# A change to a kernel

A Trainium2 kernel in raw Bass. Each change is traced through the code before it is run; then its result is given, and at the end why.

## The inputs

From the reference program:

~~~python
kernel_name = 'mk_prb_d1_jaxref_r8_fd708a'
_drawn_inputs = setup_inputs
def setup_inputs(seed: int=0):
    np.random.seed(seed)
    _w = jnp.asarray
    def _L0_attn_setup():
        import jax, jax.numpy as jnp
        import numpy as np
        N_HEADS = 16
        LOCAL_WINDOW = 64
        ROPE_BASE = 10000.0
        def _rotate_half(x):
            x1 = x[..., 0::2]
            x2 = x[..., 1::2]
            return jnp.stack((-x2, x1), axis=-1).reshape(x.shape)
        def _rope_cache(T, hd, dtype):
            half = hd // 2
            inv_freq = 1.0 / ROPE_BASE ** (jnp.arange(half, dtype=dtype) / half)
            t = jnp.arange(T, dtype=dtype)
            freqs = t[:, None] * inv_freq[None, :]
            cos = jnp.repeat(jnp.cos(freqs), 2, axis=-1)
            sin = jnp.repeat(jnp.sin(freqs), 2, axis=-1)
            return (cos, sin)
        key = jax.random.key(seed)
        k1, k2, k3, k4 = jax.random.split(key, 4)
        B, T, C = (2, 256, 128)
        x = jax.random.normal(k1, (B, T, C), dtype=jnp.float32)
        Wqkv = jax.random.normal(k2, (3 * C, C), dtype=jnp.float32) * 0.02
        Wproj = jax.random.normal(k3, (C, C), dtype=jnp.float32) * 0.02
        bproj = jax.random.normal(k4, (C,), dtype=jnp.float32) * 0.02
        return {'x': x, 'Wqkv': Wqkv, 'Wproj': Wproj, 'bproj': bproj}
    _L0_attn_in = _L0_attn_setup()
    def _L0_ffn_setup():
        import jax, jax.numpy as jnp
        import numpy as np
        NUM_EXPERTS = 8
        TOP_K = 2
        D = 128
        H = 4 * D
        B, S = (4, 256)
        key = jax.random.key(seed)
        ks = jax.random.split(key, 8)
        s = 0.02
        return {'x': jax.random.normal(ks[0], (B, S, D), dtype=jnp.float32), 'gate_w': jax.random.normal(ks[1], (NUM_EXPERTS, D), dtype=jnp.float32) * s, 'gate_b': jnp.zeros((NUM_EXPERTS,), dtype=jnp.float32), 'w1': jax.random.normal(ks[2], (NUM_EXPERTS, D, H), dtype=jnp.float32) * s, 'b1': jnp.zeros((NUM_EXPERTS, H), dtype=jnp.float32), 'w2': jax.random.normal(ks[3], (NUM_EXPERTS, H, D), dtype=jnp.float32) * s, 'b2': jnp.zeros((NUM_EXPERTS, D), dtype=jnp.float32)}
    _L0_ffn_in = _L0_ffn_setup()
    _d = {'L0_attn_x': _L0_attn_in['x'], 'L0_attn_Wqkv': _L0_attn_in['Wqkv'], 'L0_attn_Wproj': _L0_attn_in['Wproj'], 'L0_attn_bproj': _L0_attn_in['bproj'], 'L0_ffn_gate_w': _L0_ffn_in['gate_w'], 'L0_ffn_gate_b': _L0_ffn_in['gate_b'], 'L0_ffn_w1': _L0_ffn_in['w1'], 'L0_ffn_b1': _L0_ffn_in['b1'], 'L0_ffn_w2': _L0_ffn_in['w2'], 'L0_ffn_b2': _L0_ffn_in['b2']}
    _x0 = _d['L0_attn_x']
    _d['L0_attn_x'] = jax.random.normal(jax.random.fold_in(jax.random.key(seed), 1), (32, 256, 128), dtype=_x0.dtype)
    del _x0
    return _d
def setup_inputs(seed=0):
    import zlib
    import numpy as np
    out = dict(_drawn_inputs(seed))
    spreads = {'L0_ffn_gate_b': (0.0, 0.1), 'L0_ffn_b1': (0.0, 0.48), 'L0_ffn_b2': (0.0, 0.1)}
    factors = {'L0_attn_Wqkv': 6.39, 'L0_attn_Wproj': 6.27, 'L0_attn_bproj': 2.773}
    for name, (base, spread) in spreads.items():
        noise = np.random.default_rng([zlib.crc32(name.encode()), seed]).standard_normal(out[name].shape)
        drawn = base * np.exp(spread * noise) if base else spread * noise
        out[name] = jnp.asarray(drawn.astype(out[name].dtype))
    for name, factor in factors.items():
        out[name] = (out[name] * factor).astype(out[name].dtype)
    return out
~~~

## The kernel

This version passes the check below. Parts that the changes do not touch are left out, as marked.

~~~python
import concourse.bass as bass
from concourse import mybir
from contextlib import ExitStack
NT = 64
NP = 32
NU = 4 * NP
NE = 8
SL = 256
NS = 64 + 7
CUT = 16
NW = 4
NV = 2
NQ = 4
GR = (0, 4, 8, 16, 32, 48, 64)
NG = len(GR) - 1
NZ = NS * SL // 1024
AHEAD = 10
FIRST = -21
def schedule():
    order = [("stats", 0), ("norm", 0), ("turn", 0), ("stats", 1), ("norm", 1), ("turn", 1)]
    first = ((), (("less_mid", 15), ("proj", -9)), (), ())
    middle = ((("rope", 20), ("out", -4), ("yT", -8), ("mid", 16)), (("add", 19), ("lo", 15), ("mget", 3)),
# ... lines 23 to 25 left out
    def put(stages, q):
        order.extend((what, (q + d) // 4) for what, d in stages[q % 4] if 0 <= (q + d) // 4 < NP)
    ready, fetched = list(range(NT)), []
    for q in range(FIRST, NU + 11):
# ... lines 30 to 42 left out
        if 0 <= q < NU:
# ... lines 44 to 62 left out
        if 3 <= j < 3 + 10:
            order.extend([("clear", m) for m in (2 * j - 6, 2 * j - 5) if m <= NZ])
        r = j - (2 * (NG - 2) + 1)
        if 0 <= r < 8:
            order.append(("route", r))
        if r == 7:
            for u in range(NT):
                order.extend([("scatter", u, 0), ("scatter", u, 1)])
        if q > 4 * CUT:
            if len(fetched) > 2 and 4 * (fetched[0] // 2) + 11 <= q:
                order.append(("combine", fetched.pop(0)))
            while ready and len(fetched) < 4:
                fetched.append(ready[0])
                order.append(("gather", ready.pop(0)))
    while fetched or ready:
        order.append(("combine", fetched.pop(0)))
        if ready:
            fetched.append(ready[0])
            order.append(("gather", ready.pop(0)))
    return order
def attention_moe_kernel(nc, x, wqkv, wproj, bproj, gate_w, gate_b, w1, b1, w2, b2, cf, cb, out):
    f32 = mybir.dt.float32
    bf16 = mybir.dt.bfloat16
    i32 = mybir.dt.int32
    ALU = mybir.AluOpType
    ACT = mybir.ActivationFunctionType
    AX = mybir.AxisListType
    P = 128
    F = 512
    NEG = -3.0e38
    EPS = 1e-5
    SCALE = 8.0 ** -0.5
    ORDER = schedule()
    SC0, ST0 = 4 * CUT + 1 + AHEAD, 4 * CUT + 1
    Dst = [nc.dram_tensor(f"stack_{i}", (2, 6, P, 256), bf16).ap() for i in range(3)]
    Md = nc.dram_tensor("maxima", (2, 3 * 32, P), bf16).ap()
    Xs = nc.dram_tensor("slots_x", (NS * SL, P), f32).ap()
    Ys = nc.dram_tensor("slots_y", (NS * SL, P), f32).ap()
    ctx = ExitStack()
    with ctx:
        def sb(name, shape, dt=f32):
            return ctx.enter_context(nc.sbuf_tensor(name, shape, dt))
        xr = sb("xr", [P, NT, P])
        xn = sb("xn", [P, NT, P])
# ... lines 107 to 112 left out
        cf_s = sb("cf_s", [P, 128 + 1024 + 8 + NS])
        cb_s = sb("cb_s", [P, 7 * 128], bf16)
        identf = cf_s[:, 0:128]
# ... lines 116 to 119 left out
        identb = cb_s[:, 0:128]
# ... lines 121 to 125 left out
        onesb = cb_s[:, 768:896]
        bst = sb("bst", [P, 4, 6])
        mv = sb("mv", [P, NT, 2])
        nw = sb("nw", [P, 2, NT])
        nb = sb("nb", [P, NT])
        rs = sb("rs", [P, NT])
# ... lines 132 to 135 left out
        QK = sb("QK", [P, NQ, 2, 8 * 256], bf16)
        V = sb("V", [P, NV, 3, 8, 48])
# ... lines 138 to 141 left out
        PT = sb("PT", [P, 2, 1024])
# ... lines 143 to 146 left out
        wv_ = xn[:, 0:8 * NW, :].rearrange("p (n a b) c -> p n a (b c)", n=NW, a=2)
        w1b, w2b = wv_[:, :, 0, :], wv_[:, :, 1, :]
        b1b = sb("b1b", [P, NW, 4])
        b2b = xn[:, 32:32 + NW, :]
        tmp = sb("tmp", [P, 4, F])
        xs = xn[:, 36:44, :].rearrange("p (n a) c -> p n a c", a=2)
        xsT = xn[:, 44:50, :].rearrange("p (n a) c -> p n (a c)", a=2)
        hb = sb("hb", [P, 2, 4, SL])
        yb = xn[:, 50:54, :].rearrange("p (n a) c -> p n a c", a=2)
        G = sb("G", [P, NT * NE])
        t1, t2, tot, inc_ = (tmp[:, i, :] for i in range(4))
        zer = hb[:, 0, :, :].rearrange("p a b -> p (a b)")
        oh1 = hb[:, 1, 0:2, :].rearrange("p a b -> p (a b)")
        oh2 = hb[:, 1, 2:4, :].rearrange("p a b -> p (a b)")
        cb_f = hb[:, 1, :, :].rearrange("p a b -> p (a b)")[:, 0:896]
# ... lines 162 to 164 left out
        ix = sb("ix", [P, NT])
        pe_ = sb("pe_", [P, NT])
        pw = sb("pw", [P, 2, NT])
        pof = sb("pof", [P, 2, NT])
        pos = sb("pos", [P, 2, NT], i32)
        c8 = sb("c8", [P, 6, NE])
        ones8 = sb("ones8", [P, NT])
        te = sb("te", [P, 2, NS])
        tei = sb("tei", [P, NS], i32)
        g1 = xn[:, 54:62, :].rearrange("p (n a) c -> p n a c", a=2)
        o1 = sb("o1", [P, 2, P])
        o2 = sb("o2", [P, 2, P])
        ps = ctx.enter_context(nc.psum_tensor("ps", [P, 8, 512], f32))
        def semaphore(name):
            return ctx.enter_context(nc.semaphore(name))
        d_c, d_k, d_z = (semaphore(n) for n in ("d_c", "d_k", "d_z"))
        d_x = [semaphore(f"d_x{g}") for g in range(NG)]
        d_sc = [semaphore(f"d_sc{i}") for i in range(2)]
        d_w = [semaphore(f"d_w{i}") for i in range(3)]
        d_r = [semaphore(f"d_r{i}") for i in range(NQ)]
        d_m = [semaphore(f"d_m{i}") for i in range(2)]
        d_v = [semaphore(f"d_v{i}") for i in range(2)]
        d_e = [semaphore(f"d_e{i}") for i in range(4)]
        d_ew = [semaphore(f"d_ew{i}") for i in range(NW)]
        d_ey = [semaphore(f"d_ey{i}") for i in range(2)]
        d_g = [semaphore(f"d_g{i}") for i in range(4)]
        d_o = [semaphore(f"d_o{i}") for i in range(2)]
        e_xt, e_gate, e_rt, e_qk, e_v, e_split, e_sc, e_mt, e_st = (semaphore("e_" + n) for n in (
            "xt", "gate", "route", "qk", "values", "split", "scores", "maxT", "scoresT"))
        e_pv, e_ot, e_yt, e_pr, e_xs, e_up, e_dn = (semaphore("e_" + n) for n in (
            "pv", "outT", "yT", "proj", "slotT", "up", "down"))
        v_init, v_bst, v_stat, v_nrm, v_xn, v_gate, v_rt, v_rs = (semaphore("v_" + n) for n in (
            "init", "bnstats", "stat", "norm", "xn", "gate", "route", "slots"))
        v_rb, v_rc, v_mx, v_ms, v_rd, v_ys, v_att = (semaphore("v_" + n) for n in (
            "rope_b", "rope", "max", "msplit", "recip", "y", "attention"))
        v_xs, v_y, v_c1, v_c2 = (semaphore("v_" + n) for n in ("slotT", "expert", "comb1", "comb2"))
        a_xn, a_xt, a_px, a_v, a_split, a_mt = (semaphore("a_" + n) for n in (
            "xn", "xnT", "gate_exp", "v", "split", "maxT"))
        a_exp, a_os, a_yt, a_gel = (semaphore("a_" + n) for n in ("exp", "out", "yT", "gelu"))
        p_init, p_cb, p_nrm, p_b = (semaphore("p_" + n) for n in ("init", "const", "norm", "bias"))
        block = ctx.enter_context(nc.Block())
        LOADS_C = 5 * 16
        LOADS_K = 3 * 16
        ROUTED_POS, ROUTED_TE = 26, 34
        PNRM = 14
        xv = x.rearrange("(t p) c -> p t c", p=P)
        zv = Xs[0:NZ * 1024, :].rearrange("(n p j) c -> n p (j c)", p=P, j=8)
        def xn_ready(u):
            return (v_xn, u + 1) if u < 8 else (a_xn, u - 7)
        def v3(t):
            return t[:].rearrange("p (t e) -> p t e", e=NE)
        def b64(ap):
            return ap.unsqueeze(1).broadcast_to((P, NT, NE))
        def b8(ap):
            return ap.unsqueeze(2).broadcast_to((P, NT, NE))
        def qk_rows(i, g, n, s, hh, c0, w):
            return QK[64 * g:64 * g + n, s, i, hh * 256 + c0:hh * 256 + c0 + w]
        @block.sync
        def _(e):
            for g in range(NG):
                e.dma_start(xr[:, GR[g]:GR[g + 1], :], xv[:, GR[g]:GR[g + 1], :]).then_inc(d_x[g], 16)
            for what, *a in ORDER:
# ... lines 227 to 238 left out
                elif what == "load":
# ... lines 240 to 242 left out
                    e.wait_ge(p_init, 4)
                    if b >= NQ:
                        e.wait_ge(e_st, 4 * (b - NQ) + 4)
                    for i in range(2):
                        Dv = Dst[b % 3][i].rearrange("s (d h) t -> (s d) (h t)", h=16)
# ... lines 248 to 250 left out
                elif what == "clear":
                    n = a[0]
                    rows = min(1024, NS * SL - n * 1024)
                    o = zv[n] if n < NZ else Xs[NZ * 1024:NS * SL, :].rearrange("(p j) c -> p (j c)", p=P)
                    e.wait_ge(v_init, 1)
                    e.dma_start(o, zer[:, 0:rows]).then_inc(d_z, 16)
                elif what == "eload":
                    i = a[0]
                    if i == 0:
                        e.wait_ge(d_sc[0], 16 * NT)
                        e.wait_ge(d_sc[1], 16 * NT)
                    if i >= 4:
                        e.wait_ge(e_xs, i - 3)
                    e.dma_start(xs[:, i % 4, :, :], Xs[i * SL:(i + 1) * SL, :].rearrange(
                        "(s p) c -> p s c", p=P)).then_inc(d_e[i % 4], 16)
                elif what == "wload":
# ... lines 267 to 279 left out
                    if i >= NW:
                        e.wait_ge(a_gel, 4 * (i - NW) + 4)
                    e.dma_start(b1b[:, s, :], b1[bass.ds(v, 1), :].rearrange("a (p c) -> p (a c)", c=4)).then_inc(
                        d_ew[s], 16)
                    if i >= NW:
                        e.wait_ge(v_y, i - NW + 1)
                    e.dma_start(b2b[:, s, :], b2[bass.ds(v, 1), :].broadcast_to((P, P))).then_inc(d_ew[s], 16)
                elif what == "down":
                    i = a[0]
                    e.wait_ge(v_y, i + 1)
                    e.dma_start(Ys[i * SL:(i + 1) * SL, :].rearrange("(s p) c -> p s c", p=P),
                                yb[:, i % 2, :, :]).then_inc(d_ey[i % 2], 16)
                elif what == "combine":
                    u = a[0]
                    e.wait_ge(v_c2, u + 1)
                    e.dma_start(out[u * P:(u + 1) * P, :], o2[:, u % 2, :]).then_inc(d_o[u % 2], 16)
            e.wait_ge(d_o[0], 16 * NT // 2)
            e.wait_ge(d_o[1], 16 * NT // 2)
        @block.tensor
        def _(e):
            b4, b5, b6, b7 = [], [], [], []
            for what, *a in ORDER:
                if what == "turn":
                    for u0 in range(GR[a[0]], GR[a[0] + 1], 4):
                        q = u0 // 4
                        B = 4 if q % 2 else 7
# ... lines 306 to 308 left out
                        for j in range(4):
                            e.wait_ge(*xn_ready(u0 + j))
                            k = e.transpose(ps[:, B, j * P:(j + 1) * P], xn[:, u0 + j, :], identf)
                        k.then_inc(e_xt, 1)
# ... lines 313 to 354 left out
                elif what in ("less_hi", "less_mid"):
                    b = a[0]
                    m = 0 if what == "less_hi" else 1
                    e.wait_ge(a_split, 3 * b + m + 1)
# ... lines 359 to 401 left out
                elif what == "scoresT":
# ... lines 403 to 407 left out
                    else:
                        e.wait_ge(v_gate, NG)
                        e.wait_ge(v_rt, 18)
                    if a[0] == ST0:
                        e.wait_ge(a_gel, 4 * NS)
                    for blk in range(2) if t == 0 else (None,):
                        for g in range(2):
# ... lines 415 to 477 left out
                elif what == "etr":
# ... lines 479 to 482 left out
                    for j in range(2):
                        k = e.transpose(ps[:, 7, j * P:(j + 1) * P], xs[:, i % 4, j, :], identf)
# ... lines 485 to 501 left out
                elif what == "down":
# ... lines 503 to 514 left out
                    if s:
                        b5 = [(v_y, i + 1)]
                    else:
                        b4 = [(v_y, i + 1)]
        @block.vector
        def _(e):
            nrm = 0
            e.memset(zer[:], 0.0).then_inc(v_init, 1)
            for what, *a in ORDER:
# ... lines 524 to 534 left out
                elif what == "norm":
# ... lines 536 to 561 left out
                    for u in range(u0, u1):
                        e.tensor_scalar(xn[:, u, :], xr[:, u, :], mv[:, u, 0:1], rs[:, u:u + 1], ALU.subtract,
                                        ALU.mult).then_inc(v_xn, 1)
                elif what == "gates":
                    g = a[0]
# ... lines 567 to 572 left out
                elif what == "route":
                    part = a[0]
                    if part == 0:
                        e.wait_ge(v_gate, NG)
                        e.wait_ge(p_cb, 1)
                        e.tensor_scalar(c8[:, 5, :], iota8, -8.0, None, ALU.add).then_inc(v_rt, 1)
                        e.reduce_max(m1[:], v3(G), AX.X).then_inc(v_rt, 1)
                        e.wait_ge(v_rt, 2)
                        e.tensor_tensor(v3(t1), v3(G), b8(m1[:]), ALU.is_equal).then_inc(v_rt, 1)
                        e.wait_ge(v_rt, 3)
                        e.scalar_tensor_tensor(out=v3(t1), in0=v3(t1), scalar=-8.0, in1=b64(iota8), op0=ALU.mult,
                                               op1=ALU.add).then_inc(v_rt, 1)
                    elif part == 1:
                        e.wait_ge(v_rt, 4)
                        e.tensor_reduce(ix[:], v3(t1), AX.X, ALU.min).then_inc(v_rt, 1)
                        e.wait_ge(v_rt, 5)
                        e.tensor_tensor(v3(oh1), b64(c8[:, 5, :]), b8(ix[:]), ALU.is_equal).then_inc(v_rt, 1)
# ... lines 590 to 608 left out
                    elif part == 4:
# ... lines 610 to 615 left out
                        e.wait_ge(v_rt, 16)
                        e.tensor_tensor(pw[:, 1, :], pe_[:], pw[:, 0, :], ALU.mult).then_inc(v_rt, 1)
                        e.wait_ge(e_rt, 2)
                        e.tensor_copy(tot[:], ps[:, 3, :]).then_inc(v_rt, 1)
                        e.wait_ge(v_rt, 18)
                        e.wait_ge(p_init, 5)
# ... lines 622 to 714 left out
                elif what == "residual":
                    b = a[0]
                    e.wait_ge(e_pr, b + 1)
                    e.tensor_tensor(xr[:, 2 * b:2 * b + 2, :], ps[:, 7, 256:512].rearrange("p (t c) -> p t c", t=2),
                                    xr[:, 2 * b:2 * b + 2, :], ALU.add).then_inc(v_att, 1)
                elif what == "etr":
                    i = a[0]
                    e.wait_ge(e_xs, i + 1)
                    if i >= 3:
                        e.wait_ge(e_up, 2 * (i - 3) + 2)
                    e.tensor_copy(xsT[:, i % 3, :], ps[:, 7, 0:SL]).then_inc(v_xs, 1)
                elif what == "down":
                    i = a[0]
                    s = i % 2
                    e.wait_ge(e_dn, i + 1)
                    e.wait_ge(p_b, i + 1)
                    if i >= 2:
                        e.wait_ge(d_ey[s], 16 * (i // 2))
                    e.tensor_tensor(yb[:, s, :, :], ps[:, 4 + s, 0:SL].rearrange("p (j d) -> p j d", j=2),
                                    b2b[:, i % NW, :].unsqueeze(1).broadcast_to((P, 2, P)), ALU.add).then_inc(v_y, 1)
                elif what == "combine":
                    u = a[0]
                    s = u % 2
                    e.wait_ge(d_g[u % 4], 32 * (u // 4 + 1))
                    e.wait_ge(v_att, u // 2 + 1)
                    if u >= 2:
                        e.wait_ge(v_c2, u - 1)
                    e.scalar_tensor_tensor(out=o1[:, s, :], in0=g1[:, u % 4, 0, :], scalar=pw[:, 0, u:u + 1],
                                           in1=xr[:, u, :], op0=ALU.mult, op1=ALU.add).then_inc(v_c1, 1)
                    e.wait_ge(v_c1, u + 1)
                    if u >= 2:
                        e.wait_ge(d_o[s], 16 * (u // 2))
                    e.scalar_tensor_tensor(out=o2[:, s, :], in0=g1[:, u % 4, 1, :], scalar=pw[:, 1, u:u + 1],
                                           in1=o1[:, s, :], op0=ALU.mult, op1=ALU.add).then_inc(v_c2, 1)
        @block.scalar
        def _(e):
# ... lines 751 to 757 left out
            for what, *a in ORDER:
                if what == "apply":
                    g = a[0]
                    e.wait_ge(p_nrm, PNRM * (g - 1))
                    for u in range(GR[g], GR[g + 1]):
                        e.activation(xn[:, u, :], xr[:, u, :], ACT.Identity, bias=nb[:, u:u + 1],
                                     scale=rs[:, u:u + 1]).then_inc(a_xn, 1)
                elif what == "turn":
                    for u0 in range(GR[a[0]], GR[a[0] + 1], 4):
# ... lines 767 to 839 left out
        def _(e):
            e.memset(V[:].rearrange("p a w n s -> p (a w n s)"), 0.0).then_inc(p_init, 1)
            e.wait_ge(p_init, 1)
            e.memset(V[:].rearrange("p a w n (c s) -> p (a w n) c s", s=16)[:, :, 0:3:2, 8:9], 1.0).then_inc(p_init, 1)
            e.wait_ge(p_init, 2)
            e.memset(QK[32:64, :, 1, :], 1.0).then_inc(p_init, 1)
            e.wait_ge(p_init, 3)
            e.memset(QK[96:128, :, 1, :], 1.0).then_inc(p_init, 1)
            e.wait_ge(p_init, 4)
            e.memset(ones8[:], 1.0).then_inc(p_init, 1)
            e.wait_ge(p_init, 5)
            e.wait_ge(d_k, LOADS_K)
            e.tensor_copy(cb_s[:], cb_f).then_inc(p_cb, 1)
            for what, *a in ORDER:
                if what == "norm" and a[0] >= 2:
# ... lines 855 to 870 left out
                    e.tensor_tensor(n1, n2, b_, ALU.mult).then_inc(p_nrm, 1)
                    e.wait_ge(p_nrm, k + 1)
                    e.tensor_scalar(n1, n1, -1.0, 0.0, ALU.mult, ALU.add).then_inc(p_nrm, 1)
                elif what == "scatter":
                    u, n = a
                    if u == 0:
                        e.wait_ge(v_rt, ROUTED_POS)
                        e.wait_ge(d_z, 16 * (NZ + 1))
                        e.wait_ge(v_xn, 8)
                    if u >= 8:
                        e.wait_ge(a_xn, u - 7)
                    e.indirect_dma_start(out=Xs, out_offset=bass.IndirectOffsetOnAxis(ap=pos[:, n, u:u + 1], axis=0),
                                         in_=xn[:, u, :], in_offset=None).then_inc(d_sc[n], 16)
                elif what == "wload":
                    i = a[0]
                    s = i % NW
                    e.wait_ge(d_ew[s], 64 * (i // NW + 1))
                    e.wait_ge(d_k, LOADS_K)
                    e.tensor_tensor(b2b[:, s, :], b2b[:, s, :], bp_s[:], ALU.add).then_inc(p_b, 1)
                elif what == "gather":
                    u = a[0]
                    if u == 0:
                        e.wait_ge(d_ey[0], 16 * ((NS + 1) // 2))
                        e.wait_ge(d_ey[1], 16 * (NS // 2))
                    if u >= 4:
                        e.wait_ge(v_c2, u - 3)
                    for n in range(2):
                        e.indirect_dma_start(out=g1[:, u % 4, n, :], out_offset=None, in_=Ys,
                                             in_offset=bass.IndirectOffsetOnAxis(ap=pos[:, n, u:u + 1], axis=0)
                                             ).then_inc(d_g[u % 4], 16)
def _constants():
    import numpy as np
    half = 4
    inv = (1.0 / np.float32(10000.0) ** (np.arange(half, dtype=np.float32) / np.float32(half))).astype(np.float32)
    fr = (np.arange(256, dtype=np.float32)[:, None] * inv[None, :]).astype(np.float32)
    cos, sin = np.cos(fr).astype(np.float32), np.sin(fr).astype(np.float32)
    d = np.arange(8)
    sign = np.where(d % 2 == 0, -1.0, 1.0).astype(np.float32)
    C = np.repeat(cos[:, d // 2], 16, axis=1)
    S = np.repeat(sin[:, d // 2] * sign, 16, axis=1)
    C = np.concatenate([C, C], 1).reshape(2, 128, 256).transpose(1, 0, 2).reshape(128, 512)
    S = np.concatenate([S, S], 1).reshape(2, 128, 256).transpose(1, 0, 2).reshape(128, 512)
    one = np.ones((128, 1), np.float32)
    cf = np.concatenate([np.eye(128, dtype=np.float32), C, S, one * np.arange(8, dtype=np.float32),
                         one * (256.0 * np.arange(71, dtype=np.float32))], 1)
    bad = -3.0e38
    r = np.arange(128)
    row, col = r[:, None] % 64, r[None, :] % 64
    behind = np.where(col < row, bad, 0.0)
    ahead = np.where(col > row, bad, 0.0)
    own = r[None, :] < 64
    win = np.where(own, behind, ahead)
    win0 = np.where(own, ahead, bad)
    up = (r[:, None] < r[None, :]).astype(np.float32)
    cb = np.concatenate([np.eye(128), -np.eye(128), row == col, win, win0, up, np.ones((128, 128))], 1).astype(np.float32)
    return np.ascontiguousarray(cf.astype(np.float32)), np.ascontiguousarray(cb)
def kernel(**inputs):
# ... lines 928 to 942 left out
    args = [nc.dram_tensor(k, a.shape, _mybir.dt.from_np(a.dtype), kind="ExternalInput").ap()
            for k, a in arrays.items()]
    o = nc.dram_tensor("out_0", (8192, 128), _mybir.dt.float32, kind="ExternalOutput").ap()
# ... lines 946 to 949 left out
~~~

## The check

Each version is built for the chip and then run in the instruction-level simulator with its race detector on. The run must end, and the outputs must be finite and agree with the reference within bounds. A version can fail by a data race, a semaphore race, a deadlock, NaN or inf, wrong values, a read of memory that it has not written, or a refusal by the build. The simulator fills memory that was never written with NaN and refuses most reads of bytes that still belong to an earlier tile.

## Change 1, to the kernel above

~~~diff
--- before.py
+++ after.py
@@ -7,13 +7,15 @@
 NE = 8
 SL = 256
 NS = 64 + 7
-CUT = 16
+CUT = 27
 NW = 4
 NV = 2
 NQ = 4
-GR = (0, 4, 8, 16, 32, 48, 64)
+GR = (0, 4, 8, 16, 24, 32, 40, 48, 56, 64)
 NG = len(GR) - 1
-NZ = NS * SL // 1024
+W = 132
+NZ = 22
+NF = 16
 AHEAD = 10
 FIRST = -21
 def schedule():
@@ -25,7 +27,8 @@
             (("load", 13), ("qk", 21), ("turn_y", -7), ("less_hi", 17)))
     def put(stages, q):
         order.extend((what, (q + d) // 4) for what, d in stages[q % 4] if 0 <= (q + d) // 4 < NP)
-    ready, fetched = list(range(NT)), []
+    moved, done = 0, 0
+    routed = 2 * (NG - 2) + 1 + 8 + FIRST
     for q in range(FIRST, NU + 11):
         j = q - FIRST
         if q == 4 * CUT + 1:
@@ -40,6 +43,7 @@
                 if i + 1 < NS:
                     order.append(("up", i + 1))
                 order.append(("down", i))
+            order.extend([("fetch", b) for b in range(NF)])
         if 0 <= q < NU:
             order.append(("scoresT", q))
         put(first, q)
@@ -60,25 +64,24 @@
                 order.append(("gates", g - 1))
             else:
                 order.extend([("gates", 0), ("gates", 1)])
-        if 3 <= j < 3 + 10:
-            order.extend([("clear", m) for m in (2 * j - 6, 2 * j - 5) if m <= NZ])
-        r = j - (2 * (NG - 2) + 1)
+        if 0 <= j < 11:
+            order.extend([("clear", 2 * j), ("clear", 2 * j + 1)])
+        r = q - routed + 8
         if 0 <= r < 8:
             order.append(("route", r))
-        if r == 7:
-            for u in range(NT):
-                order.extend([("scatter", u, 0), ("scatter", u, 1)])
-        if q > 4 * CUT:
-            if len(fetched) > 2 and 4 * (fetched[0] // 2) + 11 <= q:
-                order.append(("combine", fetched.pop(0)))
-            while ready and len(fetched) < 4:
-                fetched.append(ready[0])
-                order.append(("gather", ready.pop(0)))
-    while fetched or ready:
-        order.append(("combine", fetched.pop(0)))
-        if ready:
-            fetched.append(ready[0])
-            order.append(("gather", ready.pop(0)))
+        while moved < 2 * NT and moved * (4 * CUT - routed) < 2 * NT * (q - routed):
+            order.append(("scatter", moved // 2, moved % 2, q + AHEAD))
+            moved += 1
+        if q > 4 * CUT + 2:
+            for k in range(done, min(NP, 2 * (q - 4 * CUT - 2))):
+                order.append(("combine", k))
+                done = k + 1
+                if k + NF < NP:
+                    order.append(("fetch", k + NF))
+                if (CUT + k) % NP < CUT:
+                    order.append(("store", (CUT + k) % NP))
+            if (q - 10) % 4 == 0 and CUT <= (q - 10) // 4 < NP:
+                order.append(("store", (q - 10) // 4))
     return order
 def attention_moe_kernel(nc, x, wqkv, wproj, bproj, gate_w, gate_b, w1, b1, w2, b2, cf, cb, out):
     f32 = mybir.dt.float32
@@ -96,27 +99,29 @@
     SC0, ST0 = 4 * CUT + 1 + AHEAD, 4 * CUT + 1
     Dst = [nc.dram_tensor(f"stack_{i}", (2, 6, P, 256), bf16).ap() for i in range(3)]
     Md = nc.dram_tensor("maxima", (2, 3 * 32, P), bf16).ap()
-    Xs = nc.dram_tensor("slots_x", (NS * SL, P), f32).ap()
-    Ys = nc.dram_tensor("slots_y", (NS * SL, P), f32).ap()
+    Xs = nc.dram_tensor("slots_x", (NS * SL, W), f32).ap()
+    Ys = nc.dram_tensor("chosen_y", (2 * (NT * 128 + 1), P), f32).ap()
     ctx = ExitStack()
     with ctx:
         def sb(name, shape, dt=f32):
             return ctx.enter_context(nc.sbuf_tensor(name, shape, dt))
         xr = sb("xr", [P, NT, P])
-        xn = sb("xn", [P, NT, P])
+        xflat = sb("xn", [P, NT * W])
+        xn = xflat[:].rearrange("p (t c) -> p t c", c=W)
         xnT = sb("xnT", [P, NT * P])
         wq_s = sb("wq_s", [P, 384])
         wp_s = sb("wp_s", [P, P])
         gw_s = sb("gw_s", [P, NE])
         bp_s = sb("bp_s", [P, P])
         gb_s = sb("gb_s", [P, NE])
-        cf_s = sb("cf_s", [P, 128 + 1024 + 8 + NS])
+        cf_s = sb("cf_s", [P, 128 + 1024 + 8 + NS + NT])
         cb_s = sb("cb_s", [P, 7 * 128], bf16)
         identf = cf_s[:, 0:128]
         cosT = cf_s[:, 128:640]
         sinT = cf_s[:, 640:1152]
         iota8 = cf_s[:, 1152:1160]
         starts = cf_s[:, 1160:1160 + NS]
+        first_row = cf_s[:, 1160 + NS:1160 + NS + NT]
         identb = cb_s[:, 0:128]
         minus = cb_s[:, 128:256]
         unit = cb_s[:, 256:384]
@@ -144,15 +149,16 @@
         rd = sb("rd", [P, 32])
         ys = sb("ys", [P, 256])
         yT = sb("yT", [P, 256])
-        wv_ = xn[:, 0:8 * NW, :].rearrange("p (n a b) c -> p n a (b c)", n=NW, a=2)
+        wv_ = xflat[:, 0:1024 * NW].rearrange("p (n a c) -> p n a c", n=NW, a=2)
         w1b, w2b = wv_[:, :, 0, :], wv_[:, :, 1, :]
         b1b = sb("b1b", [P, NW, 4])
-        b2b = xn[:, 32:32 + NW, :]
+        b2b = xflat[:, 4096:4608].rearrange("p (n c) -> p n c", n=NW)
         tmp = sb("tmp", [P, 4, F])
-        xs = xn[:, 36:44, :].rearrange("p (n a) c -> p n a c", a=2)
-        xsT = xn[:, 44:50, :].rearrange("p (n a) c -> p n (a c)", a=2)
+        xs = xflat[:, 4608:4608 + 8 * W].rearrange("p (n a c) -> p n a c", n=4, a=2)
+        xsT = xflat[:, 5664:6432].rearrange("p (n c) -> p n c", n=3)
         hb = sb("hb", [P, 2, 4, SL])
-        yb = xn[:, 50:54, :].rearrange("p (n a) c -> p n a c", a=2)
+        yb = xflat[:, 6432:7456].rearrange("p (n a c) -> p n a c", n=4, a=2)
+        gy = xflat[:, 0:NF * 512].rearrange("p (n t a c) -> p n t a c", n=NF, t=2, a=2)
         G = sb("G", [P, NT * NE])
         t1, t2, tot, inc_ = (tmp[:, i, :] for i in range(4))
         zer = hb[:, 0, :, :].rearrange("p a b -> p (a b)")
@@ -171,9 +177,9 @@
         ones8 = sb("ones8", [P, NT])
         te = sb("te", [P, 2, NS])
         tei = sb("tei", [P, NS], i32)
-        g1 = xn[:, 54:62, :].rearrange("p (n a) c -> p n a c", a=2)
-        o1 = sb("o1", [P, 2, P])
-        o2 = sb("o2", [P, 2, P])
+        to = sb("to", [P, 4, 2], i32)
+        eq = sb("eq", [P, 2, 2])
+        wt = sb("wt", [P, 4, 2])
         ps = ctx.enter_context(nc.psum_tensor("ps", [P, 8, 512], f32))
         def semaphore(name):
             return ctx.enter_context(nc.semaphore(name))
@@ -186,9 +192,9 @@
         d_v = [semaphore(f"d_v{i}") for i in range(2)]
         d_e = [semaphore(f"d_e{i}") for i in range(4)]
         d_ew = [semaphore(f"d_ew{i}") for i in range(NW)]
-        d_ey = [semaphore(f"d_ey{i}") for i in range(2)]
-        d_g = [semaphore(f"d_g{i}") for i in range(4)]
-        d_o = [semaphore(f"d_o{i}") for i in range(2)]
+        d_ey = [semaphore(f"d_ey{i}") for i in range(4)]
+        d_g = [semaphore(f"d_g{i}") for i in range(NF)]
+        d_o, d_one = semaphore("d_o"), semaphore("d_one")
         e_xt, e_gate, e_rt, e_qk, e_v, e_split, e_sc, e_mt, e_st = (semaphore("e_" + n) for n in (
             "xt", "gate", "route", "qk", "values", "split", "scores", "maxT", "scoresT"))
         e_pv, e_ot, e_yt, e_pr, e_xs, e_up, e_dn = (semaphore("e_" + n) for n in (
@@ -197,20 +203,27 @@
             "init", "bnstats", "stat", "norm", "xn", "gate", "route", "slots"))
         v_rb, v_rc, v_mx, v_ms, v_rd, v_ys, v_att = (semaphore("v_" + n) for n in (
             "rope_b", "rope", "max", "msplit", "recip", "y", "attention"))
-        v_xs, v_y, v_c1, v_c2 = (semaphore("v_" + n) for n in ("slotT", "expert", "comb1", "comb2"))
+        v_xs, v_to, v_wt, v_y, v_row, v_cmb = (semaphore("v_" + n) for n in (
+            "slotT", "slot_row", "slot_weight", "expert", "row", "combine"))
         a_xn, a_xt, a_px, a_v, a_split, a_mt = (semaphore("a_" + n) for n in (
             "xn", "xnT", "gate_exp", "v", "split", "maxT"))
         a_exp, a_os, a_yt, a_gel = (semaphore("a_" + n) for n in ("exp", "out", "yT", "gelu"))
-        p_init, p_cb, p_nrm, p_b = (semaphore("p_" + n) for n in ("init", "const", "norm", "bias"))
+        p_init, p_cb, p_nrm, p_xn, p_b, p_cmb = (semaphore("p_" + n) for n in (
+            "init", "const", "norm", "xn", "bias", "combine"))
         block = ctx.enter_context(nc.Block())
         LOADS_C = 5 * 16
         LOADS_K = 3 * 16
         ROUTED_POS, ROUTED_TE = 26, 34
         PNRM = 14
         xv = x.rearrange("(t p) c -> p t c", p=P)
-        zv = Xs[0:NZ * 1024, :].rearrange("(n p j) c -> n p (j c)", p=P, j=8)
+        zv = Xs.rearrange("(p j) c -> p (j c)", p=P).rearrange("p (n f) -> n p f", n=NZ)
+        ZF = NS * SL // P * W // NZ
+        yv = Ys[2:, :].rearrange("(t p a) c -> p t a c", p=P, a=2)
+        ov_ = out.rearrange("(t p) c -> p t c", p=P)
         def xn_ready(u):
-            return (v_xn, u + 1) if u < 8 else (a_xn, u - 7)
+            if u < 8:
+                return v_xn, u + 1
+            return (p_xn, 4 * (u // 8 - 1) + u % 8 + 1) if u % 8 < 4 else (a_xn, 4 * (u // 8 - 1) + u % 8 - 3)
         def v3(t):
             return t[:].rearrange("p (t e) -> p t e", e=NE)
         def b64(ap):
@@ -240,7 +253,6 @@
                     b = a[0]
                     s = b % NQ
                     e.wait_ge(d_w[b % 3], 96 * (b // 3 + 1))
-                    e.wait_ge(p_init, 4)
                     if b >= NQ:
                         e.wait_ge(e_st, 4 * (b - NQ) + 4)
                     for i in range(2):
@@ -249,11 +261,8 @@
                             e.dma_start(QK[64 * g:64 * g + 48, s, i, :],
                                         Dv[:, g * 2048:(g + 1) * 2048]).then_inc(d_r[s], 16)
                 elif what == "clear":
-                    n = a[0]
-                    rows = min(1024, NS * SL - n * 1024)
-                    o = zv[n] if n < NZ else Xs[NZ * 1024:NS * SL, :].rearrange("(p j) c -> p (j c)", p=P)
                     e.wait_ge(v_init, 1)
-                    e.dma_start(o, zer[:, 0:rows]).then_inc(d_z, 16)
+                    e.dma_start(zv[a[0]], zer[:, 0:ZF]).then_inc(d_z, 16)
                 elif what == "eload":
                     i = a[0]
                     if i == 0:
@@ -261,6 +270,7 @@
                         e.wait_ge(d_sc[1], 16 * NT)
                     if i >= 4:
                         e.wait_ge(e_xs, i - 3)
+                        e.wait_ge(v_to, 3 * (i - 4) + 3)
                     e.dma_start(xs[:, i % 4, :, :], Xs[i * SL:(i + 1) * SL, :].rearrange(
                         "(s p) c -> p s c", p=P)).then_inc(d_e[i % 4], 16)
                 elif what == "wload":
@@ -282,19 +292,23 @@
                     e.dma_start(b1b[:, s, :], b1[bass.ds(v, 1), :].rearrange("a (p c) -> p (a c)", c=4)).then_inc(
                         d_ew[s], 16)
                     if i >= NW:
-                        e.wait_ge(v_y, i - NW + 1)
+                        e.wait_ge(v_y, 3 * (i - NW) + 1)
                     e.dma_start(b2b[:, s, :], b2[bass.ds(v, 1), :].broadcast_to((P, P))).then_inc(d_ew[s], 16)
-                elif what == "down":
-                    i = a[0]
-                    e.wait_ge(v_y, i + 1)
-                    e.dma_start(Ys[i * SL:(i + 1) * SL, :].rearrange("(s p) c -> p s c", p=P),
-                                yb[:, i % 2, :, :]).then_inc(d_ey[i % 2], 16)
-                elif what == "combine":
-                    u = a[0]
-                    e.wait_ge(v_c2, u + 1)
-                    e.dma_start(out[u * P:(u + 1) * P, :], o2[:, u % 2, :]).then_inc(d_o[u % 2], 16)
-            e.wait_ge(d_o[0], 16 * NT // 2)
-            e.wait_ge(d_o[1], 16 * NT // 2)
+                elif what == "fetch":
+                    k = a[0]
+                    b = (CUT + k) % NP
+                    if k == 0:
+                        for i in range(4):
+                            e.wait_ge(d_ey[i], 32 * ((NS - i + 3) // 4))
+                    if k >= NF:
+                        e.wait_ge(v_cmb, k - NF + 1)
+                    e.dma_start(gy[:, k % NF, :, :, :], yv[:, 2 * b:2 * b + 2, :, :]).then_inc(d_g[k % NF], 16)
+                elif what == "store":
+                    b = a[0]
+                    e.wait_ge(v_cmb, (b - CUT) % NP + 1)
+                    e.wait_ge(v_att, b + 1)
+                    e.dma_start(ov_[:, 2 * b:2 * b + 2, :], xr[:, 2 * b:2 * b + 2, :]).then_inc(d_o, 16)
+            e.wait_ge(d_o, 16 * NP)
         @block.tensor
         def _(e):
             b4, b5, b6, b7 = [], [], [], []
@@ -308,7 +322,7 @@
                             e.wait_ge(sem, v)
                         for j in range(4):
                             e.wait_ge(*xn_ready(u0 + j))
-                            k = e.transpose(ps[:, B, j * P:(j + 1) * P], xn[:, u0 + j, :], identf)
+                            k = e.transpose(ps[:, B, j * P:(j + 1) * P], xn[:, u0 + j, 0:P], identf)
                         k.then_inc(e_xt, 1)
                         if B == 4:
                             b4 = [(a_xt, q + 1)]
@@ -355,6 +369,7 @@
                 elif what in ("less_hi", "less_mid"):
                     b = a[0]
                     m = 0 if what == "less_hi" else 1
+                    e.wait_ge(p_cb, 1)
                     e.wait_ge(a_split, 3 * b + m + 1)
                     e.matmul(ps[:, 6, :].rearrange("p (a t) -> p a t", a=2), minus, sp[:, b % 2, :, m, :], start=False,
                              stop=m == 1, skip_group_check=True).then_inc(e_split, 1)
@@ -408,6 +423,7 @@
                     else:
                         e.wait_ge(v_gate, NG)
                         e.wait_ge(v_rt, 18)
+                        e.wait_ge(d_one, 32 * NQ)
                     if a[0] == ST0:
                         e.wait_ge(a_gel, 4 * NS)
                     for blk in range(2) if t == 0 else (None,):
@@ -481,7 +497,7 @@
                         e.wait_ge(sem, v)
                     e.wait_ge(d_e[i % 4], 16 * (i // 4 + 1))
                     for j in range(2):
-                        k = e.transpose(ps[:, 7, j * P:(j + 1) * P], xs[:, i % 4, j, :], identf)
+                        k = e.transpose(ps[:, 7, j * P:(j + 1) * P], xs[:, i % 4, j, 0:P], identf)
                     k.then_inc(e_xs, 1)
                     b7 = [(v_xs, i + 1)]
                 elif what == "up":
@@ -513,9 +529,9 @@
                                          skip_group_check=True)
                     k.then_inc(e_dn, 1)
                     if s:
-                        b5 = [(v_y, i + 1)]
+                        b5 = [(v_y, 3 * i + 1)]
                     else:
-                        b4 = [(v_y, i + 1)]
+                        b4 = [(v_y, 3 * i + 1)]
         @block.vector
         def _(e):
             nrm = 0
@@ -560,7 +576,7 @@
                         nrm += 4
                     e.wait_ge(v_nrm, nrm)
                     for u in range(u0, u1):
-                        e.tensor_scalar(xn[:, u, :], xr[:, u, :], mv[:, u, 0:1], rs[:, u:u + 1], ALU.subtract,
+                        e.tensor_scalar(xn[:, u, 0:P], xr[:, u, :], mv[:, u, 0:1], rs[:, u:u + 1], ALU.subtract,
                                         ALU.mult).then_inc(v_xn, 1)
                 elif what == "gates":
                     g = a[0]
@@ -575,6 +591,7 @@
                     if part == 0:
                         e.wait_ge(v_gate, NG)
                         e.wait_ge(p_cb, 1)
+                        e.tensor_copy(xn[:, :, P], first_row).then_inc(v_row, 1)
                         e.tensor_scalar(c8[:, 5, :], iota8, -8.0, None, ALU.add).then_inc(v_rt, 1)
                         e.reduce_max(m1[:], v3(G), AX.X).then_inc(v_rt, 1)
                         e.wait_ge(v_rt, 2)
@@ -586,6 +603,7 @@
                         e.wait_ge(v_rt, 4)
                         e.tensor_reduce(ix[:], v3(t1), AX.X, ALU.min).then_inc(v_rt, 1)
                         e.wait_ge(v_rt, 5)
+                        e.tensor_scalar(xn[:, :, P + 1], ix[:], 8.0, None, ALU.add).then_inc(v_row, 1)
                         e.tensor_tensor(v3(oh1), b64(c8[:, 5, :]), b8(ix[:]), ALU.is_equal).then_inc(v_rt, 1)
                         e.wait_ge(v_rt, 6)
                         e.scalar_tensor_tensor(out=v3(t2), in0=v3(oh1), scalar=NEG, in1=v3(G), op0=ALU.mult,
@@ -615,10 +633,13 @@
                         e.reciprocal(pw[:, 0, :], m1[:]).then_inc(v_rt, 1)
                         e.wait_ge(v_rt, 16)
                         e.tensor_tensor(pw[:, 1, :], pe_[:], pw[:, 0, :], ALU.mult).then_inc(v_rt, 1)
+                        e.wait_ge(v_rt, 17)
+                        e.tensor_copy(xn[:, :, P + 3], pw[:, 1, :]).then_inc(v_row, 1)
+                        e.tensor_tensor(xn[:, :, P + 2], pw[:, 0, :], pw[:, 1, :], ALU.subtract).then_inc(v_row, 1)
                         e.wait_ge(e_rt, 2)
                         e.tensor_copy(tot[:], ps[:, 3, :]).then_inc(v_rt, 1)
                         e.wait_ge(v_rt, 18)
-                        e.wait_ge(p_init, 5)
+                        e.wait_ge(p_init, 3)
                         for ex in range(NE):
                             k = e.tensor_tensor_scan(v3(inc_)[:, :, ex], ones8[:], v3(tot)[:, :, ex], 0.0, ALU.mult,
                                                      ALU.add)
@@ -715,6 +736,8 @@
                 elif what == "residual":
                     b = a[0]
                     e.wait_ge(e_pr, b + 1)
+                    if b >= CUT:
+                        e.wait_ge(v_cmb, b - CUT + 1)
                     e.tensor_tensor(xr[:, 2 * b:2 * b + 2, :], ps[:, 7, 256:512].rearrange("p (t c) -> p t c", t=2),
                                     xr[:, 2 * b:2 * b + 2, :], ALU.add).then_inc(v_att, 1)
                 elif what == "etr":
@@ -723,29 +746,37 @@
                     if i >= 3:
                         e.wait_ge(e_up, 2 * (i - 3) + 2)
                     e.tensor_copy(xsT[:, i % 3, :], ps[:, 7, 0:SL]).then_inc(v_xs, 1)
+                    if i >= 4:
+                        e.wait_ge(d_ey[i % 4], 32 * (i // 4))
+                    first, r = eq[:, i % 2, :], xs[:, i % 4, :, :]
+                    e.tensor_scalar(first, r[:, :, P + 1], te[:, (NE - 2) % 2, i:i + 1], None,
+                                    ALU.is_equal).then_inc(v_to, 1)
+                    e.wait_ge(v_to, 3 * i + 1)
+                    e.tensor_tensor(to[:, i % 4, :], first, r[:, :, P], ALU.add).then_inc(v_to, 1)
+                    e.tensor_tensor(first, first, r[:, :, P + 2], ALU.mult).then_inc(v_to, 1)
+                    e.wait_ge(v_to, 3 * i + 3)
+                    e.tensor_tensor(wt[:, i % 4, :], first, r[:, :, P + 3], ALU.add).then_inc(v_wt, 1)
                 elif what == "down":
                     i = a[0]
                     s = i % 2
                     e.wait_ge(e_dn, i + 1)
                     e.wait_ge(p_b, i + 1)
-                    if i >= 2:
-                        e.wait_ge(d_ey[s], 16 * (i // 2))
-                    e.tensor_tensor(yb[:, s, :, :], ps[:, 4 + s, 0:SL].rearrange("p (j d) -> p j d", j=2),
+                    if i >= 4:
+                        e.wait_ge(d_ey[i % 4], 32 * (i // 4))
+                    e.tensor_tensor(yb[:, i % 4, :, :], ps[:, 4 + s, 0:SL].rearrange("p (j d) -> p j d", j=2),
                                     b2b[:, i % NW, :].unsqueeze(1).broadcast_to((P, 2, P)), ALU.add).then_inc(v_y, 1)
+                    e.wait_ge(v_y, 3 * i + 1)
+                    e.wait_ge(v_wt, i + 1)
+                    for j in range(2):
+                        e.tensor_scalar(yb[:, i % 4, j, :], yb[:, i % 4, j, :], wt[:, i % 4, j:j + 1], None,
+                                        ALU.mult).then_inc(v_y, 1)
                 elif what == "combine":
-                    u = a[0]
-                    s = u % 2
-                    e.wait_ge(d_g[u % 4], 32 * (u // 4 + 1))
-                    e.wait_ge(v_att, u // 2 + 1)
-                    if u >= 2:
-                        e.wait_ge(v_c2, u - 1)
-                    e.scalar_tensor_tensor(out=o1[:, s, :], in0=g1[:, u % 4, 0, :], scalar=pw[:, 0, u:u + 1],
-                                           in1=xr[:, u, :], op0=ALU.mult, op1=ALU.add).then_inc(v_c1, 1)
-                    e.wait_ge(v_c1, u + 1)
-                    if u >= 2:
-                        e.wait_ge(d_o[s], 16 * (u // 2))
-                    e.scalar_tensor_tensor(out=o2[:, s, :], in0=g1[:, u % 4, 1, :], scalar=pw[:, 1, u:u + 1],
-                                           in1=o1[:, s, :], op0=ALU.mult, op1=ALU.add).then_inc(v_c2, 1)
+                    b = (CUT + a[0]) % NP
+                    e.wait_ge(p_cmb, a[0] + 1)
+                    if b < CUT:
+                        e.wait_ge(v_att, b + 1)
+                    e.tensor_tensor(xr[:, 2 * b:2 * b + 2, :], xr[:, 2 * b:2 * b + 2, :], gy[:, a[0] % NF, :, 0, :],
+                                    ALU.add).then_inc(v_cmb, 1)
         @block.scalar
         def _(e):
             for o, i in ((cf_s[:, 0:128], cf[:, 0:128]), (gw_s[:], gate_w), (wq_s[:], wqkv),
@@ -755,12 +786,17 @@
                 e.dma_start(o, i).then_inc(d_k, 16)
             e.wait_ge(v_init, 1)
             e.activation(PT[:, 0, 0:8], zer[:, 0:8], ACT.Exp)
+            e.wait_ge(p_cb, 1)
+            for n in range(NQ):
+                for g in range(2):
+                    e.dma_start(QK[64 * g + 48:64 * g + 51, n, 1, :].rearrange("p (r c) -> p r c", c=P),
+                                onesb[0:3, :].unsqueeze(1).broadcast_to((3, 16, P))).then_inc(d_one, 16)
             for what, *a in ORDER:
                 if what == "apply":
                     g = a[0]
                     e.wait_ge(p_nrm, PNRM * (g - 1))
-                    for u in range(GR[g], GR[g + 1]):
-                        e.activation(xn[:, u, :], xr[:, u, :], ACT.Identity, bias=nb[:, u:u + 1],
+                    for u in range(GR[g] + 4, GR[g + 1]):
+                        e.activation(xn[:, u, 0:P], xr[:, u, :], ACT.Identity, bias=nb[:, u:u + 1],
                                      scale=rs[:, u:u + 1]).then_inc(a_xn, 1)
                 elif what == "turn":
                     for u0 in range(GR[a[0]], GR[a[0] + 1], 4):
@@ -838,18 +874,13 @@
                                      bias=b1b[:, i % NW, c:c + 1]).then_inc(a_gel, 1)
         @block.gpsimd
         def _(e):
+            e.wait_ge(d_k, LOADS_K)
+            e.tensor_copy(cb_s[:], cb_f).then_inc(p_cb, 1)
             e.memset(V[:].rearrange("p a w n s -> p (a w n s)"), 0.0).then_inc(p_init, 1)
             e.wait_ge(p_init, 1)
             e.memset(V[:].rearrange("p a w n (c s) -> p (a w n) c s", s=16)[:, :, 0:3:2, 8:9], 1.0).then_inc(p_init, 1)
             e.wait_ge(p_init, 2)
-            e.memset(QK[32:64, :, 1, :], 1.0).then_inc(p_init, 1)
-            e.wait_ge(p_init, 3)
-            e.memset(QK[96:128, :, 1, :], 1.0).then_inc(p_init, 1)
-            e.wait_ge(p_init, 4)
             e.memset(ones8[:], 1.0).then_inc(p_init, 1)
-            e.wait_ge(p_init, 5)
-            e.wait_ge(d_k, LOADS_K)
-            e.tensor_copy(cb_s[:], cb_f).then_inc(p_cb, 1)
             for what, *a in ORDER:
                 if what == "norm" and a[0] >= 2:
                     g = a[0]
@@ -871,33 +902,41 @@
                     e.tensor_tensor(n1, n2, b_, ALU.mult).then_inc(p_nrm, 1)
                     e.wait_ge(p_nrm, k + 1)
                     e.tensor_scalar(n1, n1, -1.0, 0.0, ALU.mult, ALU.add).then_inc(p_nrm, 1)
+                elif what == "apply":
+                    g = a[0]
+                    e.wait_ge(p_nrm, PNRM * (g - 1))
+                    for u in range(GR[g], GR[g] + 4):
+                        e.tensor_scalar(xn[:, u, 0:P], xr[:, u, :], mv[:, u, 0:1], rs[:, u:u + 1], ALU.subtract,
+                                        ALU.mult).then_inc(p_xn, 1)
                 elif what == "scatter":
-                    u, n = a
+                    u, n, unit_ = a
                     if u == 0:
                         e.wait_ge(v_rt, ROUTED_POS)
-                        e.wait_ge(d_z, 16 * (NZ + 1))
+                        e.wait_ge(v_row, 4)
+                        e.wait_ge(d_z, 16 * NZ)
                         e.wait_ge(v_xn, 8)
-                    if u >= 8:
-                        e.wait_ge(a_xn, u - 7)
+                        e.wait_ge(a_xn, 4 * (NG - 2))
+                        e.wait_ge(p_xn, 4 * (NG - 2))
+                    if n == 0 or u % 2:
+                        e.wait_ge(v_mx, min(unit_, NU))
                     e.indirect_dma_start(out=Xs, out_offset=bass.IndirectOffsetOnAxis(ap=pos[:, n, u:u + 1], axis=0),
                                          in_=xn[:, u, :], in_offset=None).then_inc(d_sc[n], 16)
+                elif what == "down":
+                    i = a[0]
+                    e.wait_ge(v_y, 3 * i + 3)
+                    for j in range(2):
+                        e.indirect_dma_start(out=Ys, out_offset=bass.IndirectOffsetOnAxis(ap=to[:, i % 4, j:j + 1], axis=0),
+                                             in_=yb[:, i % 4, j, :], in_offset=None).then_inc(d_ey[i % 4], 16)
+                elif what == "combine":
+                    n = a[0] % NF
+                    e.wait_ge(d_g[n], 16 * (a[0] // NF + 1))
+                    e.tensor_tensor(gy[:, n, :, 0, :], gy[:, n, :, 0, :], gy[:, n, :, 1, :], ALU.add).then_inc(p_cmb, 1)
                 elif what == "wload":
                     i = a[0]
                     s = i % NW
                     e.wait_ge(d_ew[s], 64 * (i // NW + 1))
                     e.wait_ge(d_k, LOADS_K)
                     e.tensor_tensor(b2b[:, s, :], b2b[:, s, :], bp_s[:], ALU.add).then_inc(p_b, 1)
-                elif what == "gather":
-                    u = a[0]
-                    if u == 0:
-                        e.wait_ge(d_ey[0], 16 * ((NS + 1) // 2))
-                        e.wait_ge(d_ey[1], 16 * (NS // 2))
-                    if u >= 4:
-                        e.wait_ge(v_c2, u - 3)
-                    for n in range(2):
-                        e.indirect_dma_start(out=g1[:, u % 4, n, :], out_offset=None, in_=Ys,
-                                             in_offset=bass.IndirectOffsetOnAxis(ap=pos[:, n, u:u + 1], axis=0)
-                                             ).then_inc(d_g[u % 4], 16)
 def _constants():
     import numpy as np
     half = 4
@@ -912,7 +951,8 @@
     S = np.concatenate([S, S], 1).reshape(2, 128, 256).transpose(1, 0, 2).reshape(128, 512)
     one = np.ones((128, 1), np.float32)
     cf = np.concatenate([np.eye(128, dtype=np.float32), C, S, one * np.arange(8, dtype=np.float32),
-                         one * (256.0 * np.arange(71, dtype=np.float32))], 1)
+                         one * (256.0 * np.arange(71, dtype=np.float32)),
+                         2.0 * (np.arange(64)[None, :] * 128 + np.arange(128)[:, None] + 1)], 1)
     bad = -3.0e38
     r = np.arange(128)
     row, col = r[:, None] % 64, r[None, :] % 64
~~~

### Trace

1. Diff in order, no judgement.
 - Constants: CUT 27, GR with nine groups (NG=9), W=132, NZ=22, NF=16.
 - schedule: scatters paced over units, `fetch`, `combine` and `store` replace gather/combine, 22 clears, route slots moved.
 - DRAM: Xs rows 132 wide; Ys is `chosen_y`, 2*(8192+1) rows.
 - SBUF: xn is a view of `xflat`; w, b2b, xs, xsT, yb (4 slots), gy are overlays; cf_s gains first_row; to, eq, wt replace o1, o2.
 - Semaphores: d_ey 4, d_g 16, d_one, v_to, v_wt, v_row, v_cmb, p_xn, p_cmb.
 - sync: clear, eload wait on v_to, fetch, store.
 - tensor: p_cb wait, d_one wait, 0:P slices, v_y counted by threes.
 - vector: four xn columns, slot row and weight, scaled yb, combine into xr.
 - scalar: ones DMA, half of apply. gpsimd: p_cb first, two QK memsets gone, half of apply, expert scatter, pair add.

2. Overlays. xflat has 64*132 = 8448 columns. w takes 0..4096, b2b ..4608, xs 8*132=1056 ..5664, xsT 768 ..6432, yb 1024 ..7456. These meet without overlap. gy takes 16*512 = 8192, over all of them. The first fetch waits for `32 * ((NS - i + 3) // 4)` on each d_ey. For NS=71 the slot counts are 18, 18, 18, 17, which is 71 scatters pairs. Every expert's read of w, xsT, xs and b2b precedes its scatter, so gy is free then. SBUF shrinks slightly: o1 and o2 go (2048 bytes), about 1.4 KiB comes. Semaphores come to 108 of the 256 on the core, of which some are reserved.

3. Clears. Xs is 18176 rows, 142 per partition, 142*132 = 18744 columns; /22 = 852 exactly. zer has 1024 columns. j=0..10 emits clears 0..21, and the scatter waits `d_z, 16 * NZ` = 352. Matches.

4. Apply split. u=8 gives p_xn 1, u=11 gives 4, u=12 gives a_xn 4*0+4-3 = 1, u=63 gives 4*6+7-3 = 28. Each engine makes 7 groups times 4 = 28 = 4*(NG-2). Counts agree. The gpsimd apply waits on its own `p_nrm` before reading rs; mv was consumed by that norm.

5. Row tags. v_row increments are four: first_row, ix+8, P+3, P+2. `ix` is e-8 from the -8 trick, so +8 restores e. `wait_ge(v_rt, 17)` is met by pw[:,1], written just before. Scatter waits v_row 4, so all 132 columns are written before the read. Do the first_row bytes arrive? The loads of cf columns beyond 128 are partly left out; iota8, from the same tensor, is read on the next line. No printed line denies it.

6. Scatter pacing. routed = 2*7+1+8-21 = 2, so route parts run at q=-6..1. At q=2 the test is 0<0, none; q=3 gives moved 0 and 1; q=108 has 128*106, so all 128 are out before the expert block at q=109. Waits on v_mx are q+10: 118 at q=108. Can it hang? If v_mx counts one per unit, as `min(unit_, NU)` implies, units up to 117 lie earlier in the order and below SC0=119, so vector reaches them without needing gpsimd's scatters. The increment itself is left out.

7. QK ones. Eight DMAs of 16 give 128 = 32*NQ. Destination [3, 16, 128], source onesb[0:3] repeated 16 times: equal shapes. onesb is written before `p_cb`, on which scalar waits. p_cb waits d_k, whose DMAs scalar issued earlier, so no cycle. Loads write rows 0..47 and 64..111; the ones are 48..50 and 112..114: disjoint. How many rows scoresT reads is left out; Md holds 3 * 32 rows per set, and the old memset never covered i=0, so three is consistent. Bare waits elsewhere are not printed.

8. Slot rows. Padding slots are zeros: row 0, or 1 for expert 0, weight 0. Real slots: 2*(n+1)+first, weight eq*(pw0-pw1)+pw1. yv starts at row 2, so index 2n+a matches and every row is written once. Rows 0 and 1 are hit by many slots, even within one DMA. Is that a race? The DMA page says a destination index repeated in one DMA keeps one writer's data; these rows are never read. Whether the detector reports such a dummy overwrite is unknown; this is the residual doubt. te index (NE-2)%2 = 0 depends on left-out lines.

9. xs reuse. eload i waits `v_to, 3 * (i - 4) + 3`, but the last reader of xs is the `wt` instruction, which reads `r[:, :, P + 3]` and increments v_wt instead. So could DMA i overwrite under it? The wload of i-1 waits `v_y, 3 * (i - 1 - NW) + 1`, i.e. down(i-5). `up(i-4)` precedes `down(i-5)`, and needs etr(i-4), so wt(i-4) precedes that add on vector, a strict FIFO per the TensorE page. If wload(i-1) stands before eload(i) on sync, the gap is closed. Their order is left out (schedule); the printed waits do not close it alone.

10. Expert pipeline. v_y rises by 3: 3i+1 after the PSUM read frees the bank and b2b, 3i+3 releases the scatter. yb and to reuse both wait `32 * (i // 4)` on d_ey[i%4]: i=4 needs 32, both DMAs of down(0), earlier on gpsimd. In etr, eq then add then mult then wt are separated by v_to waits 3i+1 and 3i+3. No cycle.

11. Combine. q=111 emits k=0,1; k=31 at q=126. k=0..4 are b=27..31, added to xr before residual, which waits v_cmb b-26. These combines are emitted by q=113, and the residual of 27 near q=117. k=5..31 are b=0..26 and wait v_att b+1; k=31 at 126 is after residual 26 near 114. Fetch k+16 waits v_cmb k+1. d_g[n] counts 16*(k//16+1). Stores: 27 plus q=118..134 for five, 32 in all, matching `d_o, 16 * NP`. xr [P,2,128] equals gy[:, n, :, 0, :].

12. Bias: b2b holds b2 plus bproj; the weights sum to 1, so bproj is added once, as before.

13. Weighing: no printed line fails for certain. The riskiest new access is the wt read of xs against eload; the v_y wait in wload closes it given an order not printed. The dummy rows come next as a possible race report. The forecast is a pass with some doubt toward a data race.

Verdict before the run: it passes the check (chance of passing: 68 in 100).

### Result

The version failed with a data race.

~~~text
RaceCondition: Single-core race (core 0)
WRITE(xn) without proper synchronization with prior op READ(xn) which is DVE instruction #695, but this WRITE is only synchronized with DVE instructions through #694. The current op is SDMA packets on HWDGE queue of SP (qSPDynamicHW) engines 0,1,2,3,4,5,6,7,8,9,10,11,12,13,14,15 (#361 on engine 0).
Prior Instruction I-13695 : DVE TensorTensor wait:S[v_slot_row]>=3 out=[dt.float32@wt_set:[[8, 128], [1, 2]]] in=[dt.float32@eq_set:[[4, 128], [1, 2]], dt.float32@xn_set+4739:[[8448, 128], [132, 2]]] op=AluOpType.add  update:S[v_slot_weight]++1
Current Instruction I-641 :  SP DMACopy wait:S[v_slot_row]>=3 out=[dt.float32@xn_set+4608:[[8448, 128], [132, 2], [1, 132]]] in=[dt.float32@slots_x_set+135168:[[132, 128], [16896, 2], [1, 132]]] queue=qSPDynamicHW mode=Copy oob_is_err=True cce_op=AluOpType.bypass single_packet=False ant_dge_precooked=True  update:S[d_e0]+=16
~~~

## Trying a fix

Step 9 names this fault. `I-641` is `eload` 4 (source offset 135168 = 4*256*132); its `v_slot_row` wait of 3 omits `I-13695`, which reads from 4739 = 4608+131, column `P + 3`. The repair waits on `v_wt`.

~~~diff
--- before.py
+++ after.py
@@ -271,5 +271,5 @@
                     if i >= 4:
                         e.wait_ge(e_xs, i - 3)
-                        e.wait_ge(v_to, 3 * (i - 4) + 3)
+                        e.wait_ge(v_wt, i - 3)
                     e.dma_start(xs[:, i % 4, :, :], Xs[i * SL:(i + 1) * SL, :].rearrange(
                         "(s p) c -> p s c", p=P)).then_inc(d_e[i % 4], 16)
~~~

`wt` of expert i-4 raises `v_wt` to i-3 and itself waits for the three `v_to` increments, so the new wait covers every vector read of the slot. Its own wait on `d_ey` names expert i-8 by then, so no cycle appears. The doubt left is a later fault that this one hid: unordered expert scatters all write padding rows 0 and 1 of `Ys`, which the detector may report. Chance of passing: 73 in 100.

The patched version failed with a data race.

~~~text
RaceCondition: Single-core race (core 0)
WRITE(chosen_y) without proper synchronization with prior op WRITE(chosen_y) that updates d_ey3 to 208, but this WRITE only waited on d_ey3 >= 192. Both are SDMA packets (numbered per (queue, engine) ring, over the whole run, in the order their producers registered them): prior is packets on SWDGE queue 0 (qPoolDynamic) engines 13,14,15 (#182 on engine 0); current is packets on SWDGE queue 0 (qPoolDynamic) engines 0,1,2,3,4,5,6,7,8,9,10,11,12,13,14,15 (#183 on engine 0): the two DMAs spray these bytes over their engines differently (or the simulator does not know which engine moves which byte  [cut]
[cut]
~~~

### A second try, on top of the first

The first fault is gone; the hidden doubt of step 8 now shows. The earlier write brings `d_ey3` to 208 = 13*16: its thirteenth scatter, `j` 0 of expert 3+4*6 = 27. The current write has waited only to 192, twelve scatters, and stands next on engine 0, so it is likely `j` 1 of that expert. Padding slots carry zeros, so `to` names row 0 or 1 of `Ys`. A block with padding in both halves writes such a row from two unordered DMAs; the earlier one's engines 13 to 15 fit padding in the last partitions. Trailing empty blocks would collide too, across experts. The change's `down` loop on gpsimd lacks an order. A repair can make each scatter wait for the one before, within and between experts; that keeps the dummy rows and printed API.

~~~diff
--- before.py
+++ after.py
@@ -925,5 +925,9 @@
                     i = a[0]
                     e.wait_ge(v_y, 3 * i + 3)
+                    if i:
+                        e.wait_ge(d_ey[(i - 1) % 4], 32 * ((i - 1) // 4 + 1))
                     for j in range(2):
+                        if j:
+                            e.wait_ge(d_ey[i % 4], 32 * (i // 4) + 16)
                         e.indirect_dma_start(out=Ys, out_offset=bass.IndirectOffsetOnAxis(ap=to[:, i % 4, j:j + 1], axis=0),
                                              in_=yb[:, i % 4, j, :], in_offset=None).then_inc(d_ey[i % 4], 16)
~~~

Every expert scatter now follows the landing of the previous one, so no two DMAs write row 0 or 1 unordered. For expert 27 the inner wait is 32*6+16 = 208, the count in the message. The waits name only scatters issued earlier on the same engine, so they cannot deadlock, and uncounted increments follow them. The remaining doubt is the fetch and combine phase, which the run had not reached, and repeated rows within one DMA. Chance of passing: 80 in 100.

The patched version passed the check.

The passing run confirms that ordered scatters clear the second report; it does not show which halves held padding, and the two new waits ran only together. It was not run on a chip. The patch orders every pair, because which slots hold padding follows from the routing at run time; scatters that name only real rows now wait too. The first forecast's "unordered expert scatters all write padding rows 0 and 1" is false: a half block without padding names neither.

## Why change 1 failed

Two rules decide the case. A DMA's write must be synchronized with every earlier read of its bytes by a compute instruction; the first message shows it for this pair. Before the change the transposes were the only readers of an `xs` slot, so `e.wait_ge(e_xs, i - 3)` protected its reload.

Two DMAs that write the same bytes must be ordered, as by a completion wait between them, even on one queue: within a ring a write after an earlier write is not ordered, and sharing a queue does not order writes across engines. Before the change each expert stored its own rows, `Ys[i * SL:(i + 1) * SL, :]`, so no two stores met. The shared rows came with the scatter to `chosen_y`.

On a chip nothing orders the first pair either. The DMA page gives about 0.6 µs to the first byte, so the two-element read would likely win; no run shows it, and latency is no guarantee. The second race could reach only rows 0 and 1, and `yv` starts at row 2, so the output does not depend on its winner.

The trace in hindsight. Step 9 found the pair, then closed it: "If wload(i-1) stands before eload(i) on sync, the gap is closed." That `v_y` wait stands under `if i >= NW`. For i=4 it concerns `wload` 3, and 3 < 4, so no such wait runs: trying the first trip would have shown that it closes nothing there, wherever `wload` 3 stands. Step 13 repeats the error with "the v_y wait in wload closes it given an order not printed", and its "no printed line fails for certain" falls with it. For later i the chain needs the increment of expert i-5's add to stand for the earlier `wt` of i-4 in the vector queue; no run here tests that chain.

Step 10 says the four tag operations are separated by waits; none stands between the `to` add and the multiply that overwrites `first`. No message names that pair, and it stands unchanged in the patched version.

Step 8's doubt about rows 0 and 1 was a real fault, hidden behind the first. The step asked about repeated rows within one DMA and left the rest as an unknown of the detector. The question to settle was which wait orders the two scatters of one `down`: `e.wait_ge(v_y, 3 * i + 3)` stood before both and nothing between them.

To carry over. When a DMA reuses a buffer, find its last reader and check that the DMA waits on the semaphore that reader raises, or on one raised only after that read is done, not on one that the reader merely waits on; test any borrowed wait at the first reuse, where an `if i >= NW` guard may skip it. When DMAs may write the same rows, dummy rows included, look for the completion wait, direct or through a chain, between each two of them, even if nobody reads those rows.
